# Four residual layers of group normalisation, sigmoid gating and magnitude thresholding

A Trainium2 kernel in raw Bass, and a series of changes to it. Each change is traced through the code, then its result is given.

The kernel takes blocks of four samples, held as chunks of 128 features by 512 columns, through four layers. In each layer the vector, gpsimd and scalar engines normalise `resid` over groups of 32 features and split the result into the fp16 pairs `n_hi` and `n_lo`, and the tensor engine multiplies these by split weights into one PSUM bank per output tile. The scalar engine turns each bank into a sigmoid gate, the vector engine multiplies and thresholds into the two-slot buffer `gated`, and gpsimd adds the result to `resid`, writing the sum to `stage` for the store in the last layer. Each engine has its own stream, and counting semaphores indexed by the running tile number order the streams. The first block also scales and splits the weights, the middle blocks run in `Fori` loops, and the last block's last layer runs with `more` false because nothing remains to be normalised.

## The inputs

The reference program's inputs, by name, type and shape:

~~~text
x: float32 [64, 16, 8, 1024]
L0_conv_W: float32 [1024, 1024]
L0_conv_b: float32 [1024]
L0_conv_threshold: float32 []
L1_conv_W: float32 [1024, 1024]
L1_conv_b: float32 [1024]
L1_conv_threshold: float32 []
L2_conv_W: float32 [1024, 1024]
L2_conv_b: float32 [1024]
L2_conv_threshold: float32 []
L3_conv_W: float32 [1024, 1024]
L3_conv_b: float32 [1024]
L3_conv_threshold: float32 []
~~~

## The kernel

This version passes the check below.

~~~python
from contextlib import ExitStack
import concourse.bass as bass
from concourse import mybir
P = 128
F32 = mybir.dt.float32
F16 = mybir.dt.float16
U32 = mybir.dt.uint32
ALU = mybir.AluOpType
ACT = mybir.ActivationFunctionType
LAYERS = 4
SAMPLES = 4
N_IN_SAMPLE = 128
ROWS = SAMPLES * N_IN_SAMPLE
EPS = 1e-5
X_SCALE = 256.0
W_SUM_LIMIT = 16384.0
W_SUM_FLOOR = 1e-30
GROUP = 3
TURN = 32
def build(nc, x_dram, w_dram, b_dram, thr_dram, out_dram):
    blocks, chunks = x_dram.shape[0], x_dram.shape[1]
    tiles = chunks
    steps_per_block = LAYERS * tiles
    piece = chunks * P
    with ExitStack() as ctx:
        def sb(name, shape, dt):
            return ctx.enter_context(nc.sbuf_tensor(name, shape, dt))
        def sem(name):
            return ctx.enter_context(nc.semaphore(name))
        w_hi = sb("w_hi", [P, LAYERS, tiles, piece], F16)
        w_lo = sb("w_lo", [P, LAYERS, tiles, piece], F16)
        resid = sb("resid", [P, chunks, ROWS], F32)
        normed = sb("normed", [P, chunks, ROWS], F32)
        n_hi = sb("n_hi", [P, 2, chunks, ROWS], F16)
        n_lo = sb("n_lo", [P, 2, chunks, ROWS], F16)
        gated = sb("gated", [P, 2, ROWS], F32)
        stage = sb("stage", [P, 4, ROWS], F32)
        stats = sb("stats", [P, 3, TURN], F32)
        stats_turned = sb("stats_turned", [P, 3, TURN], F32)
        group_stats = sb("group_stats", [P, 2, 2], F32)
        coef_turned = sb("coef_turned", [P, 2, 2], F32)
        coef = sb("coef", [P, 2, 2, TURN], F32)
        minus_half = sb("minus_half", [P, 1], F32)
        eps = sb("eps", [P, 1], F32)
        bias = sb("bias", [P, LAYERS, tiles], F32)
        threshold = sb("threshold", [P, LAYERS], F32)
        w_sum = sb("w_sum", [P, LAYERS, tiles], F32)
        w_max = sb("w_max", [P, LAYERS, tiles], F32)
        w_inv = sb("w_inv", [P, LAYERS, tiles], F32)
        w_scale = sb("w_scale", [P, LAYERS, tiles], F32)
        w_unscale = sb("w_unscale", [P, LAYERS, tiles], F32)
        z_scale = sb("z_scale", [P, LAYERS, tiles], F32)
        banks = ctx.enter_context(nc.psum_tensor("banks", [P, tiles, ROWS], F32))
        products = sem("products")
        gates = sem("gates")
        gated_ready = sem("gated_ready")
        magnitudes = sem("magnitudes")
        kept = sem("kept")
        summed = sem("summed")
        stats_ready = sem("stats_ready")
        turned = sem("turned")
        aggregated = sem("aggregated")
        inv_std = sem("inv_std")
        coef_ready = sem("coef_ready")
        spread = sem("spread")
        normed_ready = sem("normed_ready")
        hi_ready = sem("hi_ready")
        lo_ready = sem("lo_ready")
        var_eps = sem("var_eps")
        x_loaded = [sem(f"x_loaded{k}") for k in range(chunks)]
        stored = [sem(f"stored{j}") for j in range(4)]
        w_loaded = [sem(f"w_loaded{j}") for j in range(2)]
        w_summed = sem("w_summed")
        w_max_ready = sem("w_max_ready")
        w_limited = sem("w_limited")
        w_inverted = sem("w_inverted")
        w_scaled = sem("w_scaled")
        w_hi_ready = sem("w_hi_ready")
        w_ready = sem("w_ready")
        w_unscaled = sem("w_unscaled")
        z_scales = sem("z_scales")
        constants = sem("constants")
        params = sem("params")
        def stage_piece(q):
            return stage[:, 2 * (q % 2):2 * (q % 2) + 2, :].rearrange("p a n -> p (a n)")
        def of_sample(ap, s):
            return ap.rearrange("p (h r q) -> p h r q", h=2, q=2)[:, s // 2, :, s % 2]
        def first_tile(blk, layer):
            return blk * steps_per_block + layer * tiles
        block = ctx.enter_context(nc.Block())
        @block.sync
        def _(sp):
            def load_x(blk, k):
                sp.dma_start(resid[:, k, :], x_dram[blk, k]).then_inc(x_loaded[k], 16)
            def load_w(q):
                if q >= 2:
                    sp.wait_ge(w_ready, q - 1)
                sp.dma_start(stage_piece(q), w_dram[q // tiles, q % tiles]).then_inc(w_loaded[q % 2], 16)
            def turn_over(blk, more):
                for k in range(chunks):
                    sp.wait_ge(summed, first_tile(blk, LAYERS - 1) + k + 1)
                    if more:
                        load_x(blk + 1, k)
                    sp.dma_start(out_dram[blk, k], stage[:, k % 4, :]).then_inc(stored[k % 4], 16)
            load_w(0)
            load_w(1)
            load_x(0, 0)
            load_x(0, 1)
            sp.dma_start(bias[:], b_dram).then_inc(params, 16)
            sp.dma_start(threshold[:], thr_dram).then_inc(params, 16)
            for k in range(2, chunks):
                load_x(0, k)
            for q in range(2, LAYERS * tiles):
                load_w(q)
            turn_over(0, True)
            with sp.Fori(1, blocks - 1) as blk:
                turn_over(blk, True)
            turn_over(blocks - 1, False)
            for j in range(4):
                sp.wait_ge(stored[j], 16 * blocks * chunks // 4)
        @block.tensor
        def _(pe):
            def wait_w(layer, e, first):
                if first:
                    pe.wait_ge(w_ready, layer * tiles + e + 1)
            def add_chunk(layer, e, k):
                for w, n in ((w_hi, n_hi), (w_hi, n_lo), (w_lo, n_hi)):
                    last = nc.tensor.matmul(
                        banks[:, e, :], w[:, layer, e, k * P:(k + 1) * P], n[:, layer % 2, k, :],
                        start=(k == 0 and w is w_hi and n is n_hi), stop=(k == chunks - 1 and w is w_lo))
                if k == chunks - 1:
                    last.then_inc(products, 1)
            def layer_products(blk, layer, first):
                base = first_tile(blk, layer)
                for k in range(chunks):
                    pe.wait_ge(lo_ready, base + k + 1)
                    for e in range(GROUP):
                        if k == 0:
                            wait_w(layer, e, first)
                            if not (first and layer == 0):
                                pe.wait_ge(kept, base - tiles + e + 1)
                        add_chunk(layer, e, k)
                for e in range(GROUP, tiles):
                    wait_w(layer, e, first)
                    if not (first and layer == 0):
                        pe.wait_ge(kept, base - tiles + e + 1)
                    for k in range(chunks):
                        add_chunk(layer, e, k)
            for layer in range(LAYERS):
                layer_products(0, layer, True)
            with pe.Fori(1, blocks) as blk:
                for layer in range(LAYERS):
                    layer_products(blk, layer, False)
        @block.scalar
        def _(act):
            def sum_piece(q):
                layer, e = divmod(q, tiles)
                act.wait_ge(w_loaded[q % 2], 16 * (q // 2 + 1))
                nc.scalar.activation(w_hi[:, layer, e, :], stage_piece(q), ACT.Abs,
                                     accum_out=w_sum[:, layer, e:e + 1]).then_inc(w_summed, 1)
            def split_piece(q):
                layer, e = divmod(q, tiles)
                act.wait_ge(w_scaled, q + 1)
                nc.scalar.activation(w_hi[:, layer, e, :], stage_piece(q), ACT.Copy,
                                     scale=w_scale[:, layer, e:e + 1]).then_inc(w_hi_ready, 1)
            def gate(blk, layer, e):
                t = first_tile(blk, layer) + e
                act.wait_ge(products, t + 1)
                nc.scalar.activation(banks[:, e, :], banks[:, e, :], ACT.Sigmoid,
                                     bias=bias[:, layer, e:e + 1],
                                     scale=z_scale[:, layer, e:e + 1]).then_inc(gates, 1)
            def magnitude(blk, layer, e):
                t = first_tile(blk, layer) + e
                act.wait_ge(gated_ready, t + 1)
                nc.scalar.activation(banks[:, e, :], gated[:, e % 2, :], ACT.Abs).then_inc(magnitudes, 1)
            def normalise(n, k):
                act.wait_ge(spread, n + 1)
                for s in range(SAMPLES):
                    last = nc.scalar.activation(
                        of_sample(normed[:, k, :], s), of_sample(resid[:, k, :], s), ACT.Identity,
                        scale=coef[:, k % 2, 0, s:s + 1], bias=coef[:, k % 2, 1, s:s + 1])
                last.then_inc(normed_ready, 1)
            def high_part(n, k, half):
                act.wait_ge(normed_ready, n + 1)
                nc.scalar.activation(n_hi[:, half, k, :], normed[:, k, :], ACT.Copy,
                                     scale=X_SCALE).then_inc(hi_ready, 1)
            def finish(blk, layer, first=False, more=True):
                last_layer = layer == LAYERS - 1
                to_norm = first_tile(blk, layer) + tiles
                if first:
                    act.wait_ge(z_scales, layer + 1)
                for s in range(tiles + 2):
                    if s < tiles:
                        gate(blk, layer, s)
                    if s >= 2 and more:
                        normalise(to_norm + s - 2, s - 2)
                    if s < tiles:
                        magnitude(blk, layer, s)
                    if s >= 2 and more:
                        high_part(to_norm + s - 2, s - 2, (layer + 1) % 2)
                    if first and not last_layer:
                        if s < tiles:
                            sum_piece((layer + 1) * tiles + s)
                        if 1 <= s <= tiles:
                            split_piece((layer + 1) * tiles + s - 1)
            act.wait_ge(params, 32)
            for k in range(chunks):
                sum_piece(k)
                normalise(k, k)
                high_part(k, k, 0)
                split_piece(k)
            for layer in range(LAYERS):
                finish(0, layer, first=True)
            with act.Fori(1, blocks - 1) as blk:
                for layer in range(LAYERS):
                    finish(blk, layer)
            for layer in range(LAYERS):
                finish(blocks - 1, layer, more=layer < LAYERS - 1)
        @block.vector
        def _(dve):
            def gating(blk, layer, e):
                t = first_tile(blk, layer) + e
                dve.wait_ge(gates, t + 1)
                nc.vector.tensor_tensor(gated[:, e % 2, :], normed[:, e, :], banks[:, e, :],
                                        ALU.mult).then_inc(gated_ready, 1)
            def keep(blk, layer, e):
                t = first_tile(blk, layer) + e
                dve.wait_ge(magnitudes, t + 1)
                nc.vector.scalar_tensor_tensor(
                    out=gated[:, e % 2, :], in0=banks[:, e, :], scalar=threshold[:, layer:layer + 1],
                    in1=gated[:, e % 2, :], op0=ALU.is_ge, op1=ALU.mult).then_inc(kept, 1)
            def statistics(n, k):
                for h in range(2):
                    half = resid[:, k, h * 2 * N_IN_SAMPLE:(h + 1) * 2 * N_IN_SAMPLE]
                    last = nc.vector.bn_stats(
                        stats[:, :, 2 * h:2 * h + 2].rearrange("p v s -> p s v"), half)
                last.then_inc(stats_ready, 1)
                dve.wait_ge(stats_ready, n + 1)
                nc.vector.transpose(stats_turned[:].rearrange("p v c -> p (v c)"),
                                    stats[:].rearrange("p v c -> p (v c)")).then_inc(turned, 1)
                dve.wait_ge(constants, 3)
                dve.wait_ge(turned, n + 1)
                nc.vector.bn_aggr(group_stats[:, k % 2, :],
                                  stats_turned[:].rearrange("p v c -> p c v")).then_inc(aggregated, 1)
            def spread_coef(n, k):
                dve.wait_ge(coef_ready, n + 1)
                nc.vector.transpose(coef[:, k % 2, :, :],
                                    coef_turned[:, k % 2, :].unsqueeze(2).to_broadcast([P, 2, TURN]))\
                    .then_inc(spread, 1)
            def low_part(n, k, half):
                dve.wait_ge(hi_ready, n + 1)
                nc.vector.scalar_tensor_tensor(
                    out=n_lo[:, half, k, :], in0=normed[:, k, :], scalar=X_SCALE,
                    in1=n_hi[:, half, k, :], op0=ALU.mult, op1=ALU.subtract).then_inc(lo_ready, 1)
            def scale_piece(q):
                layer, e = divmod(q, tiles)
                col = slice(e, e + 1)
                dve.wait_ge(w_limited, q + 1)
                nc.vector.reciprocal(w_inv[:, layer, col], w_max[:, layer, col]).then_inc(w_inverted, 1)
                dve.wait_ge(w_inverted, q + 1)
                nc.vector.tensor_scalar(w_scale[:, layer, col].bitcast(U32), w_inv[:, layer, col].bitcast(U32),
                                        0x7F800000, None, ALU.bitwise_and).then_inc(w_scaled, 1)
            def low_piece(q):
                layer, e = divmod(q, tiles)
                dve.wait_ge(w_hi_ready, q + 1)
                nc.vector.scalar_tensor_tensor(
                    out=w_lo[:, layer, e, :], in0=stage_piece(q), scalar=w_scale[:, layer, e:e + 1],
                    in1=w_hi[:, layer, e, :], op0=ALU.mult, op1=ALU.subtract).then_inc(w_ready, 1)
            def layer_scales(layer):
                nc.vector.reciprocal(w_unscale[:, layer, :], w_scale[:, layer, :]).then_inc(w_unscaled, 1)
                dve.wait_ge(w_unscaled, layer + 1)
                nc.vector.tensor_scalar(z_scale[:, layer, :], w_unscale[:, layer, :], 1.0 / X_SCALE, None,
                                        ALU.mult).then_inc(z_scales, 1)
            def finish(blk, layer, first=False, more=True):
                last_layer = layer == LAYERS - 1
                to_norm = first_tile(blk, layer) + tiles
                for s in range(tiles + 2):
                    if s >= 2 and more:
                        spread_coef(to_norm + s - 2, s - 2)
                    if 2 <= s < tiles and not more:
                        dve.wait_ge(summed, first_tile(blk, layer) + s - 1)
                    if s < tiles:
                        gating(blk, layer, s)
                    if 1 <= s <= tiles and more:
                        if last_layer:
                            dve.wait_ge(x_loaded[s - 1], 16 * (blk + 2))
                        else:
                            dve.wait_ge(summed, first_tile(blk, layer) + s)
                        statistics(to_norm + s - 1, s - 1)
                    if s < tiles:
                        keep(blk, layer, s)
                    if s >= 2 and more:
                        low_part(to_norm + s - 2, s - 2, (layer + 1) % 2)
                    if first and not last_layer:
                        if s < tiles:
                            scale_piece((layer + 1) * tiles + s)
                        if 1 <= s <= tiles:
                            low_piece((layer + 1) * tiles + s - 1)
                        if s == tiles:
                            layer_scales(layer + 1)
            nc.vector.memset(minus_half[:], -0.5).then_inc(constants, 1)
            nc.vector.memset(eps[:], EPS).then_inc(constants, 1)
            nc.vector.memset(stats[:], 1.0).then_inc(constants, 1)
            dve.wait_ge(constants, 3)
            dve.wait_ge(params, 32)
            for k in range(chunks + 1):
                if k < chunks:
                    dve.wait_ge(x_loaded[k], 16)
                    statistics(k, k)
                    scale_piece(k)
                    spread_coef(k, k)
                    low_part(k, k, 0)
                    low_piece(k)
            layer_scales(0)
            for layer in range(LAYERS):
                finish(0, layer, first=True)
            with dve.Fori(1, blocks - 1) as blk:
                for layer in range(LAYERS):
                    finish(blk, layer)
            for layer in range(LAYERS):
                finish(blocks - 1, layer, more=layer < LAYERS - 1)
        @block.gpsimd
        def _(pool):
            def coefficients(n, k):
                ring = k % 2
                mean, var = group_stats[:, ring, 0:1], group_stats[:, ring, 1:2]
                std_inv, shift = coef_turned[:, ring, 0:1], coef_turned[:, ring, 1:2]
                pool.wait_ge(aggregated, n + 1)
                nc.gpsimd.tensor_tensor(var, var, eps[:], ALU.add).then_inc(var_eps, 1)
                pool.wait_ge(var_eps, n + 1)
                nc.gpsimd.tensor_tensor(std_inv, var, minus_half[:], ALU.pow).then_inc(inv_std, 1)
                pool.wait_ge(constants, 3)
                pool.wait_ge(inv_std, n + 1)
                nc.gpsimd.tensor_scalar(shift, mean, std_inv, -1.0, ALU.mult, ALU.mult).then_inc(coef_ready, 1)
            def add(blk, layer, e, first):
                t = first_tile(blk, layer) + e
                pool.wait_ge(kept, t + 1)
                if layer < LAYERS - 1:
                    out = resid[:, e, :]
                else:
                    out = stage[:, e % 4, :]
                    if not first:
                        pool.wait_ge(stored[e % 4], 32 * blk + 16 * (e // 4))
                    elif e >= 4:
                        pool.wait_ge(stored[e % 4], 16)
                nc.gpsimd.tensor_tensor(out, resid[:, e, :], gated[:, e % 2, :], ALU.add).then_inc(summed, 1)
            def limit_piece(q):
                layer, e = divmod(q, tiles)
                col = slice(e, e + 1)
                pool.wait_ge(w_summed, q + 1)
                nc.gpsimd.partition_all_reduce(w_max[:, layer, col], w_sum[:, layer, col], P,
                                               bass.bass_isa.ReduceOp.max).then_inc(w_max_ready, 1)
                pool.wait_ge(w_max_ready, q + 1)
                nc.gpsimd.tensor_scalar(w_max[:, layer, col], w_max[:, layer, col], 1.0 / W_SUM_LIMIT,
                                        W_SUM_FLOOR, ALU.mult, ALU.max).then_inc(w_limited, 1)
            def finish(blk, layer, first=False, more=True):
                to_norm = first_tile(blk, layer) + tiles
                for s in range(tiles + 1):
                    if s >= 1 and more:
                        if s < tiles:
                            coefficients(to_norm + s - 1, s - 1)
                    if s < tiles:
                        add(blk, layer, s, first)
                    if s == tiles and more:
                        coefficients(to_norm + s - 1, s - 1)
                    if first and layer < LAYERS - 1 and s < tiles:
                        limit_piece((layer + 1) * tiles + s)
            pool.wait_ge(constants, 3)
            for k in range(chunks):
                limit_piece(k)
                coefficients(k, k)
            for layer in range(LAYERS):
                finish(0, layer, first=True)
            with pool.Fori(1, blocks - 1) as blk:
                for layer in range(LAYERS):
                    finish(blk, layer)
            for layer in range(LAYERS):
                finish(blocks - 1, layer, more=layer < LAYERS - 1)
def kernel(**inputs):
    import numpy as np
    import concourse.bacc as bacc
    from concourse.bass_utils import run_bass_kernel_spmd
    x = np.asarray(inputs["x"])
    d = x.shape[-1]
    chunks, blocks = d // P, x.shape[0] // SAMPLES
    xt = x.reshape(blocks, 2, 2, N_IN_SAMPLE, chunks, P).transpose(0, 4, 5, 1, 3, 2)
    w = [np.asarray(inputs[f"L{i}_conv_W"]).reshape(chunks, P, chunks, P).transpose(0, 3, 2, 1)
         for i in range(LAYERS)]
    b = [np.asarray(inputs[f"L{i}_conv_b"]).reshape(chunks, P).T for i in range(LAYERS)]
    thr = [np.broadcast_to(np.asarray(inputs[f"L{i}_conv_threshold"]).reshape(1, 1), (P, 1))
           for i in range(LAYERS)]
    arrays = {
        "x_t": np.ascontiguousarray(xt).reshape(blocks, chunks, P, ROWS),
        "w_t": np.ascontiguousarray(np.stack(w)).reshape(LAYERS, chunks, P, chunks * P),
        "b_t": np.ascontiguousarray(np.stack(b, axis=1)),
        "thr_t": np.ascontiguousarray(np.concatenate(thr, axis=1)),
    }
    nc = bacc.Bacc("TRN2", target_bir_lowering=False, num_devices=1)
    args = [nc.dram_tensor(name, a.shape, mybir.dt.from_np(a.dtype), kind="ExternalInput").ap()
            for name, a in arrays.items()]
    out = nc.dram_tensor("out_t", (blocks, chunks, P, ROWS), F32, kind="ExternalOutput").ap()
    build(nc, *args, out)
    r = run_bass_kernel_spmd(nc, [arrays], core_ids=[0])
    got = r.results[0]["out_t"].reshape(blocks, chunks, P, 2, N_IN_SAMPLE, 2)
    return np.ascontiguousarray(got.transpose(0, 3, 5, 4, 1, 2)).reshape(x.shape)
~~~

## The check

Each version is built for the chip and then run in the instruction-level simulator with its race detector on. The run must end, and the outputs must be finite and agree with the reference within bounds. A version can fail by a data race (a PSUM bank conflict among them), a semaphore race, a deadlock, NaN or inf, wrong values, a read of memory that it has not written, or a refusal by the build. The simulator fills memory that was never written with NaN and refuses most reads of bytes that still belong to an earlier tile.

## Change 1, to the kernel above

~~~diff
--- before.py
+++ after.py
@@ -302,7 +302,6 @@
             nc.vector.memset(eps[:], EPS).then_inc(constants, 1)
             nc.vector.memset(stats[:], 1.0).then_inc(constants, 1)
             dve.wait_ge(constants, 3)
-            dve.wait_ge(params, 32)
             for k in range(chunks + 1):
                 if k < chunks:
                     dve.wait_ge(x_loaded[k], 16)
~~~

The change deletes `dve.wait_ge(params, 32)` from the head of the vector stream and leaves the scalar stream's own wait on `params` in place. Two things are to be checked: whether every vector read of `threshold` in `keep` is ordered after its DMA through the wait on `magnitudes`, and whether no vector instruction ahead of the first `keep` reads `threshold` or `bias`.

`bias[:]` and `threshold[:]` come from two DMAs that each carry `.then_inc(params, 16)`, so 32 is the full count of both. The scalar stream opens with `act.wait_ge(params, 32)`, ahead of its prologue and of every `finish`. `keep` reads `threshold[:, layer:layer + 1]` after `dve.wait_ge(magnitudes, t + 1)`, and `magnitudes` rises by one for each activation in `magnitude`, all of them issued behind that opening wait. Even the first count of 1 therefore exists only after both loads have landed.

Ahead of the first `keep` the vector stream runs the memsets, `statistics`, `scale_piece`, `spread_coef`, `low_part`, `low_piece`, `layer_scales` and one `gating`. Their inputs are `resid`, the statistics and coefficient buffers, the weight buffers, `normed`, `n_hi`, `stage` and `banks`; neither `threshold` nor `bias` is among them. `bias` is an operand of the sigmoid in `gate` alone, on the scalar engine. Those vector calls keep their own waits, such as `x_loaded`, `w_limited`, `coef_ready` and `gates`, so the deleted line was not the sole order of any access.

Verdict: it passes the check.

Result: the version passed the check.

## Change 2, to the kernel above

~~~diff
--- before.py
+++ after.py
@@ -41,7 +41,6 @@
         coef_turned = sb("coef_turned", [P, 2, 2], F32)
         coef = sb("coef", [P, 2, 2, TURN], F32)
         minus_half = sb("minus_half", [P, 1], F32)
-        eps = sb("eps", [P, 1], F32)
         bias = sb("bias", [P, LAYERS, tiles], F32)
         threshold = sb("threshold", [P, LAYERS], F32)
         w_sum = sb("w_sum", [P, LAYERS, tiles], F32)
@@ -238,8 +237,8 @@
                 dve.wait_ge(stats_ready, n + 1)
                 nc.vector.transpose(stats_turned[:].rearrange("p v c -> p (v c)"),
                                     stats[:].rearrange("p v c -> p (v c)")).then_inc(turned, 1)
-                dve.wait_ge(constants, 3)
                 dve.wait_ge(turned, n + 1)
+                dve.wait_ge(constants, 2)
                 nc.vector.bn_aggr(group_stats[:, k % 2, :],
                                   stats_turned[:].rearrange("p v c -> p c v")).then_inc(aggregated, 1)
             def spread_coef(n, k):
@@ -299,9 +298,8 @@
                         if s == tiles:
                             layer_scales(layer + 1)
             nc.vector.memset(minus_half[:], -0.5).then_inc(constants, 1)
-            nc.vector.memset(eps[:], EPS).then_inc(constants, 1)
             nc.vector.memset(stats[:], 1.0).then_inc(constants, 1)
-            dve.wait_ge(constants, 3)
+            dve.wait_ge(constants, 2)
             dve.wait_ge(params, 32)
             for k in range(chunks + 1):
                 if k < chunks:
@@ -326,11 +324,12 @@
                 mean, var = group_stats[:, ring, 0:1], group_stats[:, ring, 1:2]
                 std_inv, shift = coef_turned[:, ring, 0:1], coef_turned[:, ring, 1:2]
                 pool.wait_ge(aggregated, n + 1)
-                nc.gpsimd.tensor_tensor(var, var, eps[:], ALU.add).then_inc(var_eps, 1)
+                pool.wait_ge(constants, 2)
+                nc.gpsimd.tensor_scalar(var, var, EPS, None, ALU.add).then_inc(var_eps, 1)
                 pool.wait_ge(var_eps, n + 1)
                 nc.gpsimd.tensor_tensor(std_inv, var, minus_half[:], ALU.pow).then_inc(inv_std, 1)
-                pool.wait_ge(constants, 3)
                 pool.wait_ge(inv_std, n + 1)
+                pool.wait_ge(constants, 2)
                 nc.gpsimd.tensor_scalar(shift, mean, std_inv, -1.0, ALU.mult, ALU.mult).then_inc(coef_ready, 1)
             def add(blk, layer, e, first):
                 t = first_tile(blk, layer) + e
@@ -365,7 +364,7 @@
                         coefficients(to_norm + s - 1, s - 1)
                     if first and layer < LAYERS - 1 and s < tiles:
                         limit_piece((layer + 1) * tiles + s)
-            pool.wait_ge(constants, 3)
+            pool.wait_ge(constants, 2)
             for k in range(chunks):
                 limit_piece(k)
                 coefficients(k, k)
~~~

The change removes the `eps` buffer and its memset, adds `EPS` as an immediate through a `tensor_scalar`, and lowers every wait on `constants` from 3 to 2. Two things are to be checked: whether a count of 2 on `constants` covers the memsets of both `minus_half` and `stats` before their readers, and whether the in-place `tensor_scalar` leaves `var` plus `EPS` complete before the `ALU.pow` reads it.

Two memsets remain, on `minus_half` and on `stats`, each with `.then_inc(constants, 1)`, and no other line raises `constants`. Its ceiling is 2, reached only when both have completed. The vector stream passes `dve.wait_ge(constants, 2)` before its first `statistics`, so `bn_stats` and the transpose meet a filled `stats`. The gpsimd stream passes `pool.wait_ge(constants, 2)` before its first `coefficients`, which holds the only read of `minus_half`. The waits inside `statistics` and `coefficients` also ask for 2, so no wait for an unreachable 3 is left.

`nc.gpsimd.tensor_scalar(var, var, EPS, None, ALU.add)` reads and writes the same column, one element per partition, so no input is overwritten before its use. It raises `var_eps` by one, and `pool.wait_ge(var_eps, n + 1)` stands before the `ALU.pow`. The index `n` runs through the prologue's chunks and then `to_norm` onward without a gap, one increment each, so `n + 1` needs this call's own add. No line still names the removed `eps` buffer.

Verdict: it passes the check.

Result: the version passed the check.

## Change 3, on top of change 2

~~~diff
--- before.py
+++ after.py
@@ -237,8 +237,8 @@
                 dve.wait_ge(stats_ready, n + 1)
                 nc.vector.transpose(stats_turned[:].rearrange("p v c -> p (v c)"),
                                     stats[:].rearrange("p v c -> p (v c)")).then_inc(turned, 1)
+                dve.wait_ge(constants, 2)
                 dve.wait_ge(turned, n + 1)
-                dve.wait_ge(constants, 2)
                 nc.vector.bn_aggr(group_stats[:, k % 2, :],
                                   stats_turned[:].rearrange("p v c -> p c v")).then_inc(aggregated, 1)
             def spread_coef(n, k):
@@ -276,8 +276,6 @@
                 for s in range(tiles + 2):
                     if s >= 2 and more:
                         spread_coef(to_norm + s - 2, s - 2)
-                    if 2 <= s < tiles and not more:
-                        dve.wait_ge(summed, first_tile(blk, layer) + s - 1)
                     if s < tiles:
                         gating(blk, layer, s)
                     if 1 <= s <= tiles and more:
@@ -323,13 +321,13 @@
                 ring = k % 2
                 mean, var = group_stats[:, ring, 0:1], group_stats[:, ring, 1:2]
                 std_inv, shift = coef_turned[:, ring, 0:1], coef_turned[:, ring, 1:2]
+                pool.wait_ge(constants, 2)
                 pool.wait_ge(aggregated, n + 1)
-                pool.wait_ge(constants, 2)
                 nc.gpsimd.tensor_scalar(var, var, EPS, None, ALU.add).then_inc(var_eps, 1)
                 pool.wait_ge(var_eps, n + 1)
                 nc.gpsimd.tensor_tensor(std_inv, var, minus_half[:], ALU.pow).then_inc(inv_std, 1)
+                pool.wait_ge(constants, 2)
                 pool.wait_ge(inv_std, n + 1)
-                pool.wait_ge(constants, 2)
                 nc.gpsimd.tensor_scalar(shift, mean, std_inv, -1.0, ALU.mult, ALU.mult).then_inc(coef_ready, 1)
             def add(blk, layer, e, first):
                 t = first_tile(blk, layer) + e
@@ -364,7 +362,6 @@
                         coefficients(to_norm + s - 1, s - 1)
                     if first and layer < LAYERS - 1 and s < tiles:
                         limit_piece((layer + 1) * tiles + s)
-            pool.wait_ge(constants, 2)
             for k in range(chunks):
                 limit_piece(k)
                 coefficients(k, k)
~~~

The change reorders some waits on `constants`, removes the one at the head of the gpsimd stream, and deletes the vector wait on `summed` used when `more` is false. Two things are to be checked: whether every gpsimd read of `minus_half` follows a wait for `constants` to reach 2, and whether `add` has finished reading `gated[:, e % 2, :]` before a later `gating` overwrites that slot in the final layer.

`minus_half` is read by one instruction, the `ALU.pow` in `coefficients`, and that function now reaches `pool.wait_ge(constants, 2)` before any of its instructions. Only the memsets of `minus_half` and `stats` raise `constants`, so 2 means both are complete. `limit_piece`, which can now run earlier, touches only `w_sum` and `w_max`. This place holds.

`gated` has two slots. In the last block's last layer `more` is false, and the vector stream issues `gating` and `keep` for tile 0, the same for tile 1, then `gating` for tile 2, which writes `gated[:, 0, :]` again. It waits only for `gates`, raised by the scalar engine after `products`; neither needs this layer's gpsimd work. `add` for tile 0 reads slot 0 after `kept` and after a wait on `stored[0]`, so an earlier store can hold it back. The vector stream's last wait on gpsimd is `spread_coef` at step `tiles + 1` of the preceding layer, for coefficients issued ahead of that `add`. Nothing orders the overwrite after the read, and the residual sum can take tile 2's product for tile 0.

Verdict: it fails with a data race.

Result: the version failed with a data race.

~~~text
RaceCondition: Single-core race (core 0)
WRITE(gated) without proper synchronization with prior op READ(gated) which is Pool instruction #2173, but this WRITE is only synchronized with Pool instructions through #2172.
Prior Instruction I-6356 :  PL TensorTensor wait:S[stored0]>=480 out=[dt.float32@stage_set:[[2048, 128], [1, 512]]] in=[dt.float32@resid_set:[[4096, 128], [1, 512]], dt.float32@gated_set:[[1024, 128], [1, 512]]] op=AluOpType.add  update:S[summed]++1
Current Instruction I-5156 : DVE TensorTensor wait:S[gates]>=507 out=[dt.float32@gated_set:[[1024, 128], [1, 512]]] in=[dt.float32@normed_set+1024:[[4096, 128], [1, 512]], dt.float32@banks_set+1024:[[4096, 128], [1, 512]]] op=AluOpType.mult  update:S[gated_ready]++1
~~~

## Change 4, on top of change 2

~~~diff
--- before.py
+++ after.py
@@ -238,7 +238,6 @@
                 nc.vector.transpose(stats_turned[:].rearrange("p v c -> p (v c)"),
                                     stats[:].rearrange("p v c -> p (v c)")).then_inc(turned, 1)
                 dve.wait_ge(turned, n + 1)
-                dve.wait_ge(constants, 2)
                 nc.vector.bn_aggr(group_stats[:, k % 2, :],
                                   stats_turned[:].rearrange("p v c -> p c v")).then_inc(aggregated, 1)
             def spread_coef(n, k):
@@ -324,12 +323,10 @@
                 mean, var = group_stats[:, ring, 0:1], group_stats[:, ring, 1:2]
                 std_inv, shift = coef_turned[:, ring, 0:1], coef_turned[:, ring, 1:2]
                 pool.wait_ge(aggregated, n + 1)
-                pool.wait_ge(constants, 2)
                 nc.gpsimd.tensor_scalar(var, var, EPS, None, ALU.add).then_inc(var_eps, 1)
                 pool.wait_ge(var_eps, n + 1)
                 nc.gpsimd.tensor_tensor(std_inv, var, minus_half[:], ALU.pow).then_inc(inv_std, 1)
                 pool.wait_ge(inv_std, n + 1)
-                pool.wait_ge(constants, 2)
                 nc.gpsimd.tensor_scalar(shift, mean, std_inv, -1.0, ALU.mult, ALU.mult).then_inc(coef_ready, 1)
             def add(blk, layer, e, first):
                 t = first_tile(blk, layer) + e
~~~

The change deletes the waits on `constants` inside `statistics` and `coefficients` and keeps those at the heads of the vector and gpsimd streams. Two things are to be checked: whether the head waits precede every use of `stats` and `minus_half` on their engines, and whether the waits on `turned`, `aggregated`, `var_eps` and `inv_std` still order each remaining read after its producer.

`constants` is raised once by the memset of `minus_half` and once by that of `stats`, and no printed line lowers it. `dve.wait_ge(constants, 2)` stands after the memsets and before the loop that makes the first `statistics` call, so every `bn_stats` write and transpose read of `stats` follows it in the vector stream. `pool.wait_ge(constants, 2)` stands before the loop that makes the first `coefficients` call, the only reader of `minus_half`. Once passed, a count of 2 stays valid for the later layers and the `Fori` blocks.

Inside `statistics`, `bn_aggr` reads `stats_turned` behind `dve.wait_ge(turned, n + 1)`, raised by the transpose that wrote it. In `coefficients`, `aggregated` covers `mean` and `var` from `bn_aggr`, `var_eps` covers the in-place add before the `ALU.pow`, and `inv_std` covers `std_inv` before the last `tensor_scalar`. Each of these semaphores rises by one per call and `n` advances by one, so a threshold of `n + 1` needs the current call's producer. The deleted waits repeated conditions already met.

Verdict: it passes the check.

Result: the version passed the check.
